# A change to a kernel

A Trainium2 kernel in raw Bass. Each change is traced through the code before it is run; then its result is given, and at the end why.

## The inputs

From the reference program:

~~~python
kernel_name = 'mk_prb_d2_jaxref_r8_25bf72'
~~~

The reference program's inputs, by name, type and shape:

~~~text
L0_attn_x: float32 [4, 256, 512]
L0_attn_Win: float32 [64, 512]
L0_attn_bin: float32 [64]
L0_attn_ln1_w: float32 [4, 64]
L0_attn_ln1_b: float32 [4, 64]
L0_attn_phz_re: float32 [4, 64]
L0_attn_phz_im: float32 [4, 64]
L0_attn_lc_re: float32 [4, 64]
L0_attn_lc_im: float32 [4, 64]
L0_attn_sc_lin: float32 [4, 64]
L0_attn_ln2_w: float32 [4, 64]
L0_attn_ln2_b: float32 [4, 64]
L0_attn_W1: float32 [4, 256, 64]
L0_attn_b1: float32 [4, 256]
L0_attn_W2: float32 [4, 64, 256]
L0_attn_b2: float32 [4, 64]
L0_attn_lnl_w: float32 [64]
L0_attn_lnl_b: float32 [64]
L0_attn_Wout: float32 [512, 64]
L0_attn_bout: float32 [512]
L0_ffn_gate_t: int32 [1792, 512]
L0_ffn_up_t: int32 [1792, 512]
L0_ffn_down_t: int32 [512, 1792]
L0_ffn_gate_s: float32 [1792]
L0_ffn_up_s: float32 [1792]
L0_ffn_down_s: float32 [512]
L1_attn_mask: int32 [512, 512]
L1_attn_weight: float32 [512, 512]
L1_attn_bias: float32 [512]
L1_ffn_U1: float32 [512, 128]
L1_ffn_V1: float32 [128, 2752]
L1_ffn_U2: float32 [1376, 128]
L1_ffn_V2: float32 [128, 512]
L1_ffn_b1: float32 [2752]
L1_ffn_b2: float32 [512]
~~~

## The kernel

This version passes the check below. Parts that the changes do not touch are left out, as marked.

~~~python
from contextlib import ExitStack
import concourse.bass as bass
from concourse import mybir
F32 = mybir.dt.float32
F32R = mybir.dt.float32r
F16 = mybir.dt.float16
BF16 = mybir.dt.bfloat16
I32 = mybir.dt.int32
ALU = mybir.AluOpType
ACT = mybir.ActivationFunctionType
AX = mybir.AxisListType
P = 128
NTOK, D = 1024, 512
NBLK = 2
BT = NTOK // NBLK
TPB = BT // P
KT = D // P
SEQ = 256
SPB = BT // SEQ
DEPTH, DIM, DFF = 4, 64, 256
FH = DFF // P
FF = 1792
FT = FF // P
INTER, RANK = 1376, 128
IT = -(-INTER // P)
MB = 32
QUAD = 32
ROWPARTS = 3
HSCALE = DIM
EPS = 1e-5
FIRST_LOADS = 4
NSTAGE = 5
UNITS = 3
FIRST = 2
RING = 6
DPIECES = 4
EARLY = (("ident", P), ("sign", 1), ("gate_s", FT), ("up_s", FT), ("re", DEPTH), ("im", DEPTH),
         ("lc_p", DEPTH), ("lc_q", DEPTH), ("scl", DEPTH), ("ln1_w", DEPTH), ("ln1_b", DEPTH),
         ("ln2_w", DEPTH), ("ln2_b", DEPTH), ("lnl_w", 1), ("lnl_b", 1), ("b1", DEPTH * FH),
         ("fb_gate", IT), ("fb_up", IT))
LATE = (("win", KT * DIM), ("w2", DEPTH * FH * DIM), ("twocentre", DIM), ("blockones", P))
def columns(parts):
    at, n = {}, 0
    for name, width in parts:
        at[name] = n
        n += width
    return at, n
EARLY_AT, N_EARLY = columns(EARLY)
LATE_AT, N_LATE = columns(LATE)
def chunks_of(total):
    return [(c, min(c + D, total)) for c in range(0, total, D)]
V1_CHUNKS = chunks_of(2 * INTER)
U2_CHUNKS = chunks_of(IT * RANK)
def dense_order():
    dense = []
    for b in range(NBLK):
        for f in range(FT):
            dense += [("gate", b, f), ("up", b, f)]
        for t in range(TPB):
            dense += [("down", b, t, q) for q in range(DPIECES)]
    dense.insert(U1_AT, ("u1", 0))
    dense += [("hidden", 0, i) for i in range(IT)]
    dense += [("attn", 0, 0), ("hidden_end", 0), ("attn", 0, 1), ("zcopy", 0), ("attn", 0, 2),
              ("out", 0, 0), ("out", 0, 1), ("attn", 0, 3), ("u1", 1), ("out", 0, 2), ("out", 0, 3)]
    hidden = [("hidden", 1, i) for i in range(IT)]
    dense += hidden[:2] + [("attn", 1, 0)] + hidden[2:]
    dense += [("attn", 1, 1), ("hidden_end", 1), ("attn", 1, 2), ("zcopy", 1), ("attn", 1, 3)]
    dense += [("out", 1, t) for t in range(TPB)]
    return dense
def chain(b):
    jobs = [[("win", b), ("ln", b)], [("scale", b)]]
    for l in range(DEPTH):
        jobs += [[("t1", b, l)], [("scan", b, l)], [("zhigh", b, l)], [("zlow", b, l)], [("z", b, l), ("ln", b)],
                 [("scale", b)], [("t3", b, l)], [("low", b, l)], [("w1", b, l)], [("wlow", b, l)],
                 [("w2", b, l), ("ln", b)], [("scale", b)]]
    return jobs + [[("tf", b)], [("low", b, DEPTH)], [("wo", b, 0), ("wo", b, 1)], [("wo", b, 2), ("wo", b, 3)]]
def norm_big(layer, b):
    return ([[("stats", layer, b, t)] for t in range(TPB)] + [[("root", layer, b, 0, TPB)]]
            + [[("norm", layer, b, t)] for t in range(TPB)])
def build_order():
    dense = dense_order()
    after = [[] for _ in dense]
    def place(slots, jobs):
        assert len(slots) == len(jobs)
        for at, job in zip(slots, jobs):
            after[int(at)].append((at, job))
# ... lines 87 to 112 left out
    for step, rest in zip(dense, after):
# ... lines 114 to 117 left out
PROLOGUE = (("xt", 0), ("load", 1), ("seed", 0), ("stats", 0), ("root", 0), ("load", 0), ("stats", 1), ("stats", 2),
# ... lines 119 to 123 left out
ACT_NORMS = (3,)
FIRST_DVE = TPB - len(ACT_NORMS)
WORK = {"gate": 4096, "up": 4096, "first": 2048, "down": 1792, "xt": 1024, "yt": 1024, "t1": 1024, "t3": 1024,
        "tf": 1024, "win": 4400, "z": 800, "w1": 2048, "w2": 2600, "wo": 1024, "u1": 6144, "hidden": 4608,
        "hidden_end": 4608, "attn": 6144, "out": 1536}
DRAIN = 2800
EARLY_GROWTHS = 4
WARM = 15
ROOTN = 16
GROWTHS = SEQ.bit_length() - 1
LAG = 3
CODE_LOADS = (("gate", 2, 6), ("up", 2, 6), ("gate", 6, 14), ("up", 6, 14), ("down", 0, 7), ("down", 7, 14))
U1_AT = 85
LOAD_AT = (0, 0, 0, 5.9)
GROW_AT = (0, 0, 0, 1.5, 1.5, 1.5)
LN_AT = (1.9, 2.8, 3.3, 4.2, 6.4, 10.4, 10.8, 12.3, 13)
TABLE_AT = (7.6, 14.9, 24.8, 52.7)
XT_AT = (12.1, 12.4, 13.8, 14.7)
PREP_AT = (0.2, 0.6, 0.8, 0.8)
W1_AT = (15.2, 28.4)
W2_AT = (16.3,)
WOUT_AT = (23.9,)
XBIAS_AT = (18, 43.6)
MASK_AT = (40.7, 45.2, 58, 60.7, 76.7)
# ... lines 148 to 150 left out
CHAIN_AT = ((4.4, 7.4, 9.2, 9.2, 11.1, 11.7, 12.8, 13.6, 15.9, 16.2, 17.4, 18.8, 20, 22.4, 24.9, 24.9, 24.9, 27.2, 29.5, 31.5, 33, 34.5, 35.3, 35.5, 37.2, 40, 41.4, 42.6, 42.9, 42.9, 44.7, 45.9, 47, 47, 49.5, 49.8, 52.1, 53.1, 55.3, 55.3, 57.2, 57.4, 58.8, 60.2, 61.2, 61.2, 64.7, 65.1, 68.3, 68.3, 72.2, 73.7, 74.8, 74.8), (16.3, 18.4, 19.7, 20.6, 20.8, 21.2, 24.8, 26.5, 29.2, 29.3, 31.6, 32.7, 33.4, 34.7, 35.3, 37, 37.5, 38.4, 40, 40.8, 42.8, 42.8, 44.1, 44.1, 46, 48.8, 49.2, 49.7, 50.2, 50.4, 52.1, 53.4, 55.5, 55.7, 58.6, 58.6, 60.4, 62.8, 63, 64.5, 65.6, 65.6, 68.4, 70.6, 72.9, 73.8, 76.6, 76.8, 78, 79.6, 81, 81.6, 84.7, 84.7))
WMASK_AT = (73.4, 87.3, 87.3, 87.9)
W_AT = (83.9, 91.8, 92.2, 94.3)
LN1_AT = ((75.1, 77.7, 77.7, 78.2, 78.7, 80.8, 81.6, 81.6, 81.6, 82.6, 82.6, 82.8, 82.8), (86.7, 95.6, 96.7, 100.9, 101, 101.9, 101.9, 101.9, 103.2, 103.3, 104.8, 104.8, 105.1))
YBIAS_AT = ((102, 108.4, 108.8, 108.8), (111.6, 118.7, 120.2, 123.2))
V2_AT = (96.7,)
def place_psum(order):
    begins, clock = {}, 0
    for step in order:
        begins[step] = clock
        clock += WORK.get(step[0], 0)
    def free_at(key):
        kind, b, *rest = (*key, 0)[:4] if len(key) > 1 else (*key, 0)
        last = {"t1": ("zlow", b, *rest[:1]), "t3": ("low", b, *rest[:1]), "tf": ("low", b, DEPTH),
                "w1": ("wlow", b, *rest[:1]), "attn": ("out", b, *rest[:1]),
                "down": ("down", b, *rest[:1], DPIECES - 1), "hgate": ("hidden", b, *rest[:1]), "xt": ("xl", b, *rest[:1]),
                "hup": ("hidden", b, *rest[:1])}.get(kind, key)
        return begins.get(last, 0) + WORK.get(last[0], 0) + DRAIN
    where, turns, free = {}, [0] * (RING + 2), [0] * RING
    def take(key, bank=None):
        if bank is None:
            bank = min(range(RING), key=lambda i: (free[i], i))
            free[bank] = free_at(key)
        turns[bank] += 1
        where[key] = (bank, turns[bank])
    for f in range(FIRST):
        for kind in ("gate", "up"):
            take((kind, 0, f))
            free[where[kind, 0, f][0]] = begins["first", TPB - 1, f] + DRAIN
    for step in order:
        kind = step[0]
        if kind in ("gate", "up") and step[1] == 0 and step[2] < FIRST:
            continue
        if kind == "xt" and step[1] == 0 and step[2] >= 2:
            take(step, RING + step[2] - 2)
        elif kind in ("xt", "yt", "t1", "t3", "tf", "wo", "maskones", "gate", "up", "u1"):
            take(step)
        elif kind == "down":
# ... lines 189 to 196 left out
        elif kind == "attn":
            take(step, RING + 1 if step[2] == 0 else None)
        elif kind == "hidden_end":
            take(("zsum", step[1]), RING)
    return where
def two_layers(nc: bass.Bass, x, gate, up, down, mask, weight, v1, u2, u1, v2, params, params2, wide64,
# ... lines 203 to 205 left out
    casts = [s[1:] for s in order if s[0] == "cast"]
    ternary = {e: [c for c in casts if c[0] in ("gate", "up") and e == "act"]
               for e in ("act", "dve")}
    general = [c for c in casts if c[0] in ("U1", "V1", "U2", "w", "V2")]
    small = [c for c in casts if c[0] in ("W1", "Wout")]
    source = {"gate": gate, "up": up, "down": down, "mask": mask, "w": weight}
    with ExitStack() as ctx:
        def sb(name, shape, dt=F32, at=ctx):
            return at.enter_context(nc.sbuf_tensor(name, shape, dt))
        def sem(name):
            return ctx.enter_context(nc.semaphore(name))
        def overlay(first, second):
            size = lambda group: sum(w * (2 if dt == F16 else 4) for _, w, dt in group)
            small, large = sorted((first, second), key=size)
            with ExitStack() as s:
                tiles = {n: s.enter_context(nc.sbuf_tensor(n, [P, w], dt)) for n, w, dt in small}
            tiles |= {n: ctx.enter_context(nc.sbuf_tensor(n, [P, w], dt)) for n, w, dt in large}
            return tiles
        X = sb("X", [P, NTOK // P, D])
        XN = sb("XN", [P, TPB, D])
        stage = sb("stage", [P, NSTAGE, D], I32)
        early, late = sb("early", [P, N_EARLY]), sb("late", [P, N_LATE])
        W1h, W1l = sb("W1h", [P, DEPTH * DFF], F16), sb("W1l", [P, DEPTH * DFF], F16)
        Wouth, Woutl = sb("Wouth", [P, D], F16), sb("Woutl", [P, D], F16)
        ones = sb("ones", [P, P], BF16)
        bc = sb("bc", [P, 2, D])
        rowp = sb("rowp", [P, DEPTH + 1, DIM], BF16)
        centre16 = sb("centre16", [P, DIM], F16)
        r0 = overlay([("xh0", KT * BT, F16), ("xl0", KT * BT, F16), ("winp", 2 * KT * DIM, F16),
                      ("w2p", 2 * DEPTH * FH * DIM, F16)],
                     [("yh0", KT * BT, F32R), ("yl0", KT * BT, F32R)])
        r5 = overlay([("xh1", KT * BT, F16), ("xl1", KT * BT, F16)], [("U2h", IT * RANK, F32R)])
        r6 = overlay([(f"xs{b}", BT, F16) for b in range(NBLK)], [("ph", BT, F32R)])
        xs = [r6[f"xs{b}"][:] for b in range(NBLK)]
        r1 = overlay([("gatew", FT * D, F16), ("upw", FT * D, F16)],
                     [("V1h", FT * D // 2, F32R), ("V1l", FT * D // 2, F32R)])
        r2 = overlay([("hidh", FT * BT, F16), ("hidl", FT * BT, F16)],
                     [("yh1", KT * BT, F32R), ("yl1", KT * BT, F32R),
                      ("acth", UNITS * BT, F32R), ("actl", UNITS * BT, F32R)])
        r3 = overlay([("downw", FT * D, F16)],
                     [("V2h", D, F32R), ("V2l", D, F32R), ("zh", BT, F32R), ("zl", BT, F32R),
                      ("bias", 2 * D, F32)])
        U2l = sb("U2l", [P, IT * RANK], F32R)
        mini = []
        for b in range(NBLK):
            mini += [(f"lno{b}", TPB * P, F32), (f"sh{b}", BT, F16), (f"sl{b}", BT, F16),
                     (f"yffh{b}", FH * BT, F16), (f"yffl{b}", FH * BT, F16)]
        r4 = overlay(mini + [("rot", DEPTH * SEQ, F32), ("rot_t", 2 * SEQ, F32),
                             ("fine", DEPTH * 2 * (ROOTN + 1), F32), ("coarse", DEPTH * 2 * (ROOTN + 1), F32),
                             ("turned", 2 * DEPTH * ROOTN, F32), ("prod", DEPTH * 2 * ROOTN, F32)],
                     [("Wh", KT * D, F32R), ("Wl", KT * D, F32R)])
        U1h, U1l = sb("U1h", [P, KT * RANK], F32R), sb("U1l", [P, KT * RANK], F32R)
        silu = sb("silu", [P, UNITS, BT])
        hid = sb("hid", [P, UNITS, BT])
        tmp = sb("tmp", [P, D])
        plow = sb("plow", [P, BT], F32R)
        st = sb("st", [P, TPB, 6])
        nmr = sb("nmr", [P, 2, TPB])
        mv = sb("mv", [P, TPB, 2])
        sq = [sb(f"sq{b}", [P, TPB, DIM + 1]) for b in range(NBLK)]
        wsum = sb("wsum", [P, DEPTH * FH])
        var = [sb(f"var{i}", [P, TPB]) for i in range(NBLK + 1)]
        root = [sb(f"root{i}", [P, TPB]) for i in range(NBLK + 1)]
        powers = sb("powers", [P, 2, TPB])
        pz = sb("pz", [P, 8, DEPTH])
        scan0 = sb("scan0", [P, DEPTH])
        rad = sb("rad", [P, DEPTH])
        warm = sb("warm", [P, 1])
        msum = sb("msum", [P, KT * D // MB])
        m01 = sb("m01", [P, KT * D // MB])
        tile = lambda group, name, a: group[name][:].rearrange("p (a n) -> p a n", a=a)
        winp = r0["winp"][:].rearrange("p (i k d) -> p i k d", i=2, k=KT)
        w2p = r0["w2p"][:].rearrange("p (i l h d) -> p i l h d", i=2, l=DEPTH, h=FH)
        xh = [tile(r0, "xh0", KT), tile(r5, "xh1", KT)]
        xl = [tile(r0, "xl0", KT), tile(r5, "xl1", KT)]
        yh = [tile(r0, "yh0", KT), tile(r2, "yh1", KT)]
        yl = [tile(r0, "yl0", KT), tile(r2, "yl1", KT)]
        codes = {"gate": tile(r1, "gatew", FT), "up": tile(r1, "upw", FT), "down": tile(r3, "downw", FT)}
        hidh, hidl = tile(r2, "hidh", FT), tile(r2, "hidl", FT)
        acth, actl = tile(r2, "acth", UNITS), tile(r2, "actl", UNITS)
        lno = [tile(r4, f"lno{b}", TPB) for b in range(NBLK)]
        sh, sl = ([r4[f"{n}{b}"][:] for b in range(NBLK)] for n in ("sh", "sl"))
# ... lines 288 to 292 left out
        prod = r4["prod"][:].rearrange("p (l a t c) -> p l a t c", l=DEPTH, a=2, c=2)
        Wh, Wl = tile(r4, "Wh", KT), tile(r4, "Wl", KT)
        split = {"U1": (U1h[:], U1l[:]), "V1": (r1["V1h"][:], r1["V1l"][:]),
                 "U2": (r5["U2h"][:], U2l[:]), "V2": (r3["V2h"][:], r3["V2l"][:]),
                 "w": (r4["Wh"][:], r4["Wl"][:]), "W1": (W1h[:], W1l[:]), "Wout": (Wouth[:], Woutl[:])}
        ph, pl = r6["ph"][:], plow[:]
        zh, zl = (r3[n][:] for n in ("zh", "zl"))
        def col(name, i=0, n=1):
            tile, at = (early, EARLY_AT[name]) if name in EARLY_AT else (late, LATE_AT[name])
            return tile[:, at + i:at + i + n]
# ... lines 303 to 305 left out
        DOWN_S, BOUT = range(2)
        bias = tile(r3, "bias", 2)
        banks = [ctx.enter_context(nc.psum_tensor(f"bank{i}", [P, D], F32)) for i in range(RING + 2)]
        hrow = [banks[RING + b][:, 0:TPB * DIM] for b in range(NBLK)]
        h = [hrow[b].rearrange("p (t d) -> p t d", t=TPB) for b in range(NBLK)]
        x_in = [sem(f"x_in{t}") for t in range(NTOK // P)]
        prm_in, late_in, bc_in, row64_in = sem("prm_in"), sem("late_in"), sem("bc_in"), sem("row64_in")
        bias_in = sem("bias_in")
        stage_in = [sem(f"stage_in{i}") for i in range(NSTAGE)]
        full = [sem(f"psum_full{i}") for i in range(RING + 2)]
        dve_chain, pool_chain = sem("dve_chain"), sem("pool_chain")
        xn_ready = sem("xn_ready")
# ... lines 318 to 322 left out
        part_hi, part_lo = sem("part_hi"), sem("part_lo")
# ... lines 324 to 329 left out
        hid_hi, hid_lo = sem("hid_hi"), sem("hid_lo")
# ... lines 331 to 342 left out
        p_hi, p_lo, z_hi, z_lo = sem("p_hi"), sem("p_lo"), sem("z_hi"), sem("z_lo")
# ... lines 344 to 355 left out
        def wait_full(eng, key):
            bank, turn = psum_at[key]
            eng.wait_ge(full[bank], turn)
# ... lines 359 to 380 left out
        def wait_bank(pe, key):
            bank, turn = psum_at[key]
            if turn > 1:
                pe.wait_ge(*released(tenant[bank, turn - 1]))
        def bank_of(key):
            return banks[psum_at[key][0]]
        def full_of(key):
            return full[psum_at[key][0]]
        def landed(eng, cast):
            n = casts.index(cast)
            eng.wait_ge(stage_in[n % NSTAGE], 16 * (n // NSTAGE + 1))
        def wait_codes(eng, *cast):
            for by in codes_ready:
                if cast in ternary[by]:
                    eng.wait_ge(codes_ready[by], ternary[by].index(cast) + 1)
            for i, (kind, first, end) in enumerate(CODE_LOADS):
                if kind == cast[0] and first <= cast[1] < end:
                    eng.wait_ge(codes_in[i], 16)
        def slot(cast):
            return casts.index(cast) % NSTAGE
        def chunk_range(kind, i):
            c0, c1 = {"V1": V1_CHUNKS, "U2": U2_CHUNKS}[kind][i] if kind in ("V1", "U2") else \
                (i * D, (i + 1) * D)
            return c0, c1
        def unit(b, f):
            return b * FT + f
        def unit1(b, i):
            return NBLK * FT + b * IT + i
        rows_of = lambda i: min(P, INTER - i * P)
        ln_count = 2 * DEPTH + 1
        def outer(eng, l, part, work):
            n = [P, ROOTN, ROOTN]
            dst = rot[:, l, :].rearrange("p (a c) -> p a c", a=ROOTN)
            tmp_ = rot_t[:, work, :].rearrange("p (a c) -> p a c", a=ROOTN)
            if part == 2:
                return eng.tensor_tensor(dst, dst, tmp_, ALU.add)
            return eng.tensor_tensor(tmp_ if part else dst, turned[:, part, l, :].unsqueeze(2).to_broadcast(n),
                                     fine[:, l, 0:ROOTN, part].unsqueeze(1).to_broadcast(n), ALU.mult)
        block = ctx.enter_context(nc.Block())
        @block.sync
        def _(sp):
            def load(n):
                kind, i = casts[n]
                if n >= NSTAGE:
# ... lines 425 to 427 left out
                    elif before in general:
                        sp.wait_ge(part_lo, general.index(before) + 1)
                    elif before in small:
                        sp.wait_ge(small_lo, small.index(before) + 1)
# ... lines 432 to 442 left out
                if kind not in ("gate", "up", "down", "mask"):
                    dst = dst.bitcast(F32)
                sp.dma_start(dst, src).then_inc(stage_in[n % NSTAGE], 16)
            sp.dma_start(X[:, 0, 0:D // 2], x[0][:, 0:D // 2]).then_inc(x_in[0], 16)
            for t in range(1, TPB):
# ... lines 448 to 469 left out
        def _(pe):
            def transpose_tile(key, ready, count):
                wait_bank(pe, key)
                pe.wait_ge(ready, count)
                for k in range(KT):
                    mm = pe.transpose(bank_of(key)[:, k * P:(k + 1) * P],
                                      XN[:, key[2], k * P:(k + 1) * P], ident)
                mm.then_inc(full_of(key), 1)
            def three_passes(dst, lhs, rhs, first, last):
                pe.matmul(dst, lhs[0], rhs[0], start=first, stop=False)
                pe.matmul(dst, lhs[0], rhs[1], start=False, stop=False)
                return pe.matmul(dst, lhs[1], rhs[0], start=False, stop=last)
            def low_rank_down(b, i):
                n = unit1(b, i)
                pe.wait_ge(hid_lo, n + 1)
                if i == 0:
                    if b == 0:
                        pe.wait_ge(part_lo, general.index(("U2", 0)) + 1)
                        pe.wait_ge(ln_ready[0], ln_count)
                    else:
                        pe.wait_ge(z_lo, 1)
                if b == 0 and i * RANK // D > 0:
                    pe.wait_ge(part_lo, general.index(("U2", i * RANK // D)) + 1)
                K, c = rows_of(i), slice(i * RANK, (i + 1) * RANK)
                mm = three_passes(banks[RING][:], [w[0:K, c] for w in split["U2"]],
                                  [a[0:K, n % UNITS, :] for a in (acth, actl)], i == 0, i == IT - 1)
                return mm.then_inc(full[RING] if i == IT - 1 else act_used, 1)
            def add_row(b, i, first):
                n = ROWPARTS * QUAD
                pe.matmul(hrow[b], ones[0:n, :], rowp[0:n, i:i + 1, :].to_broadcast([n, TPB, DIM]),
                          start=first, stop=False, skip_group_check=True)
            def gate_up(key, c, f):
                kind, b = key[0:2]
                for k in range(KT):
                    w = codes[kind][:, f, k * P:(k + 1) * P]
                    pe.matmul(bank_of(key)[:, c], w, xh[b][:, k, c], start=(k == 0), stop=False)
                    mm = pe.matmul(bank_of(key)[:, c], w, xl[b][:, k, c], start=False, stop=(k == KT - 1))
                return mm
            def constants():
                pe.matmul(banks[0][:], ones[:], ones[:, 0:1].to_broadcast([P, D]), start=True, stop=True)
# ... lines 510 to 513 left out
            for step in order:
# ... lines 515 to 599 left out
                elif kind in ("gate", "up") and (step[1] > 0 or step[2] >= FIRST):
# ... lines 601 to 603 left out
                    pe.wait_ge(xt_lo, TPB * (b + 1))
                    gate_up(step, slice(0, BT), f).then_inc(full_of(step), 1)
                elif kind == "down":
                    _, b, t, q = step
# ... lines 608 to 611 left out
                    for f in range(edges[q], edges[q + 1]):
                        if t == 0:
                            wait_codes(pe, "down", f)
                            pe.wait_ge(hid_lo, unit(b, f) + 1)
                        for part in (hidh, hidl):
                            mm = pe.matmul(bank_of(key)[:], part[:, f, t * P:(t + 1) * P],
# ... lines 618 to 626 left out
                elif kind == "u1":
                    b = step[1]
                    wait_bank(pe, step)
                    pe.wait_ge(yt_lo, TPB * (b + 1))
                    pe.wait_ge(part_lo, general.index(("U1", 0)) + 1)
                    for k in range(KT):
                        c = slice(k * RANK, (k + 1) * RANK)
# ... lines 634 to 636 left out
                elif kind == "hidden":
                    _, b, i = step
                    if i == 0:
                        pe.wait_ge(p_lo, b + 1)
                    if b == 0:
                        pe.wait_ge(part_lo, general.index(("V1", (INTER + i * P + rows_of(i) - 1) // D)) + 1)
                    for key, off in ((("hgate", b, i), 0), (("hup", b, i), INTER)):
                        wait_bank(pe, key)
                        c = slice(off + i * P, off + i * P + rows_of(i))
                        three_passes(bank_of(key)[0:rows_of(i), :], [w[:, c] for w in split["V1"]],
                                     [ph, pl], True, True).then_inc(full_of(key), 1)
                    if i >= LAG:
                        low_rank_down(b, i - LAG)
# ... lines 650 to 653 left out
                elif kind == "attn":
                    _, b, t = step
                    wait_bank(pe, step)
                    if b == 0:
                        pe.wait_ge(part_lo, general.index(("w", KT - 1)) + 1)
                    if (b, t) == (0, 0):
                        pe.wait_ge(ln_ready[1], ln_count)
# ... lines 661 to 664 left out
                elif kind == "out":
                    _, b, t = step
                    pe.wait_ge(z_lo, b + 1)
                    pe.wait_ge(part_lo, general.index(("V2", 0)) + 1)
                    c = slice(t * P, (t + 1) * P)
                    key = ("attn", b, t)
# ... lines 671 to 673 left out
        def _(act):
            def hidden_hi(n):
                act.wait_ge(hid_ready, n + 1)
                if n < NBLK * FT:
                    if n == FT:
                        wait_full(act, ("down", 0, TPB - 1))
                    act.activation(hidh[:, n % FT, :], hid[:, n % UNITS, :], ACT.Copy).then_inc(hid_hi, 1)
                else:
                    b, i = divmod(n - NBLK * FT, IT)
                    K = rows_of(i)
                    if i >= UNITS:
                        act.wait_ge(act_used, b * (IT - 1) + i - UNITS + 1)
                    act.activation(acth[0:K, n % UNITS, :], hid[0:K, n % UNITS, :],
                                   ACT.Copy).then_inc(hid_hi, 1)
# ... lines 688 to 693 left out
            for step in order:
# ... lines 695 to 706 left out
                elif kind == "xt":
# ... lines 708 to 710 left out
                    c = slice(t * P, (t + 1) * P)
                    act.activation(xh[b][:, :, c], src, ACT.Copy).then_inc(xt_hi, 1)
                elif kind == "winparts":
                    act.wait_ge(late_in, 16)
# ... lines 715 to 728 left out
                elif kind == "yt":
                    _, b, t = step
                    wait_full(act, step)
                    src = bank_of(step)[:].rearrange("p (k n) -> p k n", k=KT)
                    act.activation(yh[b][:, :, t * P:(t + 1) * P], src, ACT.Copy).then_inc(yt_hi, 1)
                elif kind == "ln":
                    b = step[1]
# ... lines 736 to 766 left out
                elif kind == "gate":
                    _, b, f = step
                    n = unit(b, f)
                    if n >= UNITS:
                        act.wait_ge(hid_ready, n - UNITS + 1)
                    wait_full(act, step)
                    act.activation(silu[:, n % UNITS, :], bank_of(step)[:], ACT.Silu,
# ... lines 774 to 778 left out
                elif kind == "u1":
                    wait_full(act, step)
                    act.activation(ph, bank_of(step)[:], ACT.Copy).then_inc(p_hi, 1)
                elif kind == "hidden":
                    _, b, i = step
                    n = unit1(b, i)
                    K = rows_of(i)
                    act.wait_ge(hid_ready, n - UNITS + 1)
                    wait_full(act, ("hgate", b, i))
                    act.activation(silu[0:K, n % UNITS, :], bank_of(("hgate", b, i))[0:K, :], ACT.Silu,
# ... lines 789 to 793 left out
                elif kind == "zcopy":
                    wait_full(act, ("zsum", step[1]))
                    act.activation(zh, banks[RING][:], ACT.Copy).then_inc(z_hi, 1)
            last = NTOK // P - 1
            act.wait_ge(out_ready, last + 1)
            act.dma_start(out[last][:, D // 2:D], X[:, last, D // 2:D]).then_inc(last_done, 16)
        @block.vector
        def _(dve):
            counts = {}
            def emit(ins, signal=dve_chain, hold=True):
                counts[id(signal)] = counts.get(id(signal), 0) + 1
                ins.then_inc(signal, 1)
                if hold:
                    dve.wait_ge(signal, counts[id(signal)])
            def less_mean(rows, total, signal=dve_chain):
                emit(dve.tensor_reduce(total, rows, AX.X, ALU.add))
                emit(dve.scalar_tensor_tensor(out=rows, in0=rows, scalar=float(HSCALE),
                                              in1=total.unsqueeze(2).to_broadcast(list(rows.shape)),
                                              op0=ALU.mult, op1=ALU.subtract), signal)
            emit(dve.memset(ones[:], 1.0 / QUAD), ones_ready)
            mini_norms = [0] * NBLK
            for step in order:
# ... lines 816 to 834 left out
                elif kind == "norm":
# ... lines 836 to 841 left out
                    before = layer * NBLK + b - 1
                    if before >= 0:
                        wait_full(dve, ("yt" if before >= NBLK else "xt", before % NBLK, t))
                    emit(dve.tensor_scalar(XN[:, t, :], X[:, n, :], mv[:, t, 0:1], root[NBLK][:, t:t + 1],
                                           ALU.subtract, ALU.mult), xn_ready)
                elif kind == "offset":
                    t = step[1]
                    dve.wait_ge(root_ready[NBLK], t + 1)
                    emit(dve.tensor_scalar(nmr[:, 1, t:t + 1], mv[:, t, 0:1], root[NBLK][:, t:t + 1], -1.0,
                                           ALU.mult, ALU.mult), offset_ready)
                elif kind == "xl":
                    _, b, t = step
                    dve.wait_ge(xt_hi, b * TPB + t + 1)
                    c = slice(t * P, (t + 1) * P)
                    src = bank_of(("xt", b, t))[:].rearrange("p (k n) -> p k n", k=KT)
                    emit(dve.tensor_tensor(xl[b][:, :, c], src, xh[b][:, :, c], ALU.subtract), xt_lo)
                elif kind == "yt":
                    _, b, t = step
                    dve.wait_ge(yt_hi, b * TPB + t + 1)
                    c = slice(t * P, (t + 1) * P)
                    src = bank_of(step)[:].rearrange("p (k n) -> p k n", k=KT)
                    emit(dve.tensor_tensor(yl[b][:, :, c], src, yh[b][:, :, c].bitcast(F32),
                                           ALU.subtract), yt_lo)
                elif kind == "table" and step[1] == 0:
                    dve.wait_ge(tables_ready, 1)
                    for part in range(3):
                        emit(outer(dve, 0, part, 0), hold=part > 0)
                elif kind == "rows":
                    n = (DEPTH + 1) * DIM
                    raw = tmp[:, 0:n].rearrange("p (l d) -> p l d", d=DIM)
                    dve.wait_ge(row64_in, 16)
                    less_mean(raw, wsum[0:P, 0:DEPTH + 1])
                elif kind == "rowparts":
                    raw = tmp[:, 0:(DEPTH + 1) * DIM].rearrange("p (l d) -> p l d", d=DIM)
                    parts = [slice(i * QUAD, (i + 1) * QUAD) for i in range(ROWPARTS)]
                    whole = slice(0, ROWPARTS * QUAD)
                    emit(dve.tensor_copy(rowp[whole], raw[whole]))
                    emit(dve.tensor_tensor(raw[whole], raw[whole], rowp[whole], ALU.subtract))
                    emit(dve.tensor_copy(rowp[parts[1]], raw[parts[1]]), hold=False)
                    emit(dve.tensor_copy(rowp[parts[2]], raw[parts[2]]))
                    emit(dve.tensor_tensor(raw[parts[2]], raw[parts[2]], rowp[parts[2]], ALU.subtract))
                    emit(dve.tensor_copy(rowp[parts[2]], raw[parts[2]]), row_ready)
                elif kind == "winparts":
                    emit(dve.tensor_copy(winp[:, 0], winT))
                    emit(dve.tensor_tensor(winp[:, 1], winT, winp[:, 0], ALU.subtract), win_parted)
                elif kind == "w2parts":
                    emit(dve.tensor_copy(w2p[:, 0], w2T))
                    emit(dve.tensor_tensor(w2p[:, 1], w2T, w2p[:, 0], ALU.subtract), w2_parted)
                elif kind == "centre":
                    if step[1] == "win":
# ... lines 892 to 904 left out
                elif kind == "scale":
# ... lines 906 to 911 left out
                    else:
                        src = h[b].unsqueeze(2).to_broadcast([P, TPB, 2, DIM])
                        dst = lno[b].rearrange("p t (c d) -> p t c d", c=2)
                        by = root[b][:].unsqueeze(2).unsqueeze(3).to_broadcast([P, TPB, 2, DIM])
                        emit(dve.tensor_tensor(dst, src, by, ALU.mult), ln_ready[b])
                elif kind == "low":
                    b = step[1]
                    dve.wait_ge(y_ready[b], 2 * step[2] + 2 if step[2] < DEPTH else 2 * DEPTH + 1)
                    exact = bank_of(("t3", b, step[2]) if step[2] < DEPTH else ("tf", b))[0:DIM, :]
                    emit(dve.tensor_tensor(xs[b][DIM:P, :], exact, xs[b][0:DIM, :], ALU.subtract), low_ready[b])
                elif kind == "zlow":
                    _, b, l = step
                    dve.wait_ge(scan_hi[b], l + 1)
                    emit(dve.tensor_tensor(sl[b], bank_of(("t1", b, l))[:], sh[b], ALU.subtract), z_ready[b])
                elif kind == "wlow":
                    _, b, l = step
                    for half in range(FH):
                        dve.wait_ge(ff_exact[b], FH * l + half + 1)
                        emit(dve.tensor_tensor(yffl[b][:, half, :], bank_of(("w1", b, l, half))[:],
                                               yffh[b][:, half, :], ALU.subtract), ff_ready[b])
                elif kind == "scan":
                    _, b, l = step
# ... lines 934 to 947 left out
                elif kind == "cast" and step[1:] in small:
                    n = small.index(step[1:])
                    c0, c1 = chunk_range(*step[1:])
                    hi, lo = split[step[1]]
                    dve.wait_ge(small_hi, n + 1)
                    emit(dve.scalar_tensor_tensor(out=lo[:, c0:c1], in0=stage[:, slot(step[1:]), :].bitcast(F32),
                                                  scalar=float(HSCALE), in1=hi[:, c0:c1], op0=ALU.mult,
                                                  op1=ALU.subtract), small_lo)
                elif kind == "cast" and step[1:] not in ternary["act"]:
                    _, what, i = step
                    landed(dve, step[1:])
                    c0, c1 = chunk_range(what, i)
                    src = stage[:, slot(step[1:]), 0:c1 - c0]
                    if what in codes:
                        emit(dve.tensor_copy(codes[what][:, i, :], src), codes_ready["dve"])
                    elif what == "mask":
                        nb = D // MB
                        emit(dve.tensor_reduce(msum[:, i * nb:(i + 1) * nb],
                                               src.rearrange("p (a n) -> p a n", n=MB), AX.X, ALU.add),
                             masked)
                    else:
                        src = src.bitcast(F32)
                        if what == "V1":
                            wait_full(dve, ("up", 1, 2 * i + 1))
                        if what == "U2":
                            wait_full(dve, ("up", 1, FT - 1))
                        if what == "V2":
                            wait_full(dve, ("down", 1, TPB - 1))
                        if what == "w":
                            dve.wait_ge(w_masked, i + 1)
                        hi = split[what][0]
                        emit(dve.tensor_copy(hi[:, c0:c1], src), part_hi)
                elif kind == "maskones":
                    wait_full(dve, step)
                    emit(dve.tensor_scalar(m01[:], bank_of(step)[:, 0:KT * D // MB], 0.0, None,
                                           ALU.is_gt), mask_on)
                elif kind == "up":
                    _, b, f = step
                    n = unit(b, f)
                    if n >= UNITS:
                        dve.wait_ge(hid_lo, n - UNITS + 1)
                    dve.wait_ge(silu_ready, n + 1)
                    wait_full(dve, step)
                    emit(dve.scalar_tensor_tensor(out=hid[:, n % UNITS, :], in0=bank_of(step)[:],
                                                  scalar=col("up_s", f), in1=silu[:, n % UNITS, :],
                                                  op0=ALU.mult, op1=ALU.mult), hid_ready)
                elif kind == "down" and step[3] == DPIECES - 1:
                    _, b, t, _ = step
                    n = b * TPB + t
                    wait_full(dve, ("down", b, t))
                    if n == 0:
                        dve.wait_ge(bc_in, 16)
                    if t == 0:
                        dve.wait_ge(x_biased, TPB * (b + 1))
                    whole = bank_of(("down", b, t))[:]
                    emit(dve.tensor_tensor(whole, whole, bc[:, DOWN_S, :], ALU.mult))
                    emit(dve.tensor_tensor(X[:, n, :], X[:, n, :], whole, ALU.add), down_read)
                elif kind == "wo":
                    _, b, t = step
                    n = b * TPB + t
                    wait_full(dve, step)
                    dve.wait_ge(x_biased, TPB * (b + 1))
                    emit(dve.scalar_tensor_tensor(out=X[:, n, :], in0=bank_of(step)[:], scalar=1.0 / HSCALE,
                                                  in1=X[:, n, :], op0=ALU.mult, op1=ALU.add), wo_added[b])
                elif kind == "u1":
                    dve.wait_ge(p_hi, step[1] + 1)
                    emit(dve.tensor_tensor(pl, bank_of(step)[:], ph.bitcast(F32), ALU.subtract), p_lo)
                elif kind == "hidden":
                    _, b, i = step
                    n = unit1(b, i)
                    K = rows_of(i)
                    key = ("hup", b, i)
                    dve.wait_ge(hid_lo, n - UNITS + 1)
                    dve.wait_ge(silu_ready, n + 1)
                    wait_full(dve, key)
                    emit(dve.scalar_tensor_tensor(out=hid[0:K, n % UNITS, :], in0=bank_of(key)[0:K, :],
                                                  scalar=col("fb_up", i)[0:K, :],
                                                  in1=silu[0:K, n % UNITS, :],
                                                  op0=ALU.add, op1=ALU.mult), hid_ready)
                elif kind == "zcopy":
                    dve.wait_ge(z_hi, step[1] + 1)
                    emit(dve.tensor_tensor(zl, banks[RING][:], zh.bitcast(F32), ALU.subtract), z_lo)
                elif kind == "out":
                    _, b, t = step
                    n = b * TPB + t
                    dve.wait_ge(y_biased, n + 1)
                    wait_full(dve, ("attn", b, t))
                    emit(dve.tensor_tensor(X[:, n, :], X[:, n, :], bank_of(("attn", b, t))[:],
                                           ALU.add), out_ready)
        @block.gpsimd
        def _(pool):
            done = [0]
            def link(ins):
                done[0] += 1
                ins.then_inc(pool_chain, 1)
                pool.wait_ge(pool_chain, done[0])
            link(pool.memset(powers[:, 0, :], -0.5))
            link(pool.memset(powers[:, 1, :], 0.5))
            for b in range(NBLK):
                pool.memset(sq[b][:, :, DIM:DIM + 1], EPS * HSCALE ** 2).then_inc(eps_ready, 1)
            for start in (fine, coarse):
                link(pool.memset(start[:, :, 0, 0:1], 1.0))
                link(pool.memset(start[:, :, 0, 1:2], 0.0))
            rooted = [0] * NBLK + [0]
            def inverse_root(i, t=0, n=TPB):
                rooted[i] += 1
                pool.wait_ge(var_ready[i], rooted[i])
                pool.tensor_tensor(root[i][:, t:t + n], var[i][:, t:t + n], powers[:, 0, t:t + n],
                                   ALU.pow).then_inc(root_ready[i], 1)
            for step in order:
                kind = step[0]
                if kind == "seed" and step[1] == 0:
                    re, im = col("re", 0, DEPTH), col("im", 0, DEPTH)
                    s2, whole, inv, size, zero, re1, im1, c1 = (pz[:, i, :] for i in range(8))
                    pool.wait_ge(prm_in, 16)
                    link(pool.tensor_tensor(s2, re, re, ALU.mult))
                    link(pool.tensor_tensor(c1, im, im, ALU.mult))
                    link(pool.tensor_tensor(s2, s2, c1, ALU.add))
                    link(pool.tensor_scalar(zero, s2, 0.0, None, ALU.is_equal))
                    link(pool.tensor_tensor(whole, s2, zero, ALU.add))
# ... lines 1068 to 1075 left out
                elif kind == "seed":
                    link(pool.tensor_tensor(scan0[:], fine[:, :, 1, 0], col("lc_p", 0, DEPTH), ALU.mult))
                    link(pool.tensor_scalar(c1, col("lc_q", 0, DEPTH), col("sign"), None, ALU.mult))
                    link(pool.tensor_tensor(c1, fine[:, :, 1, 1], c1, ALU.mult))
                    link(pool.tensor_tensor(scan0[:], scan0[:], c1, ALU.add))
                elif kind == "grow":
                    half, i = divmod(step[1], GROWTHS // 2)
# ... lines 1083 to 1131 left out
                        if b == 1:
                            pool.wait_ge(xn_act, t + 1)
                        pool.tensor_tensor(X[:, n, :], X[:, n, :], bc[:, BOUT, :],
                                           ALU.add).then_inc(x_biased, 1)
                elif kind == "ybias":
                    n = step[1] * TPB + step[2]
                    if n == 0:
                        pool.wait_ge(bias_in, 16)
                        link(pool.tensor_tensor(bias[:, 0, :], bias[:, 0, :], bias[:, 1, :], ALU.add))
                    pool.wait_ge(xn_ready, FIRST_DVE + n + 1)
                    pool.tensor_tensor(X[:, n, :], X[:, n, :], bias[:, 0, :], ALU.add).then_inc(y_biased, 1)
                elif kind == "up":
                    n = unit(step[1], step[2])
                    pool.wait_ge(hid_hi, n + 1)
                    pool.tensor_tensor(hidl[:, n % FT, :], hid[:, n % UNITS, :], hidh[:, n % FT, :],
                                       ALU.subtract).then_inc(hid_lo, 1)
                elif kind == "hidden":
                    n = unit1(step[1], step[2])
                    K = rows_of(step[2])
                    pool.wait_ge(hid_hi, n + 1)
                    pool.tensor_tensor(actl[0:K, n % UNITS, :], hid[0:K, n % UNITS, :],
                                       acth[0:K, n % UNITS, :].bitcast(F32), ALU.subtract).then_inc(hid_lo, 1)
                elif kind == "wmask":
                    cast, nb = ("w", step[1]), D // MB
                    landed(pool, cast)
                    pool.wait_ge(mask_on, 1)
                    on = m01[:, cast[1] * nb:(cast[1] + 1) * nb].unsqueeze(2).to_broadcast([P, nb, MB])
                    blocks = stage[:, slot(cast), :].bitcast(F32).rearrange("p (a n) -> p a n", n=MB)
                    pool.tensor_tensor(blocks, blocks, on, ALU.mult).then_inc(w_masked, 1)
                elif kind == "cast" and step[1:] in general:
                    n = general.index(step[1:])
                    c0, c1 = chunk_range(*step[1:])
                    hi, lo = split[step[1]]
                    pool.wait_ge(part_hi, n + 1)
                    pool.tensor_tensor(lo[:, c0:c1], stage[:, slot(step[1:]), 0:c1 - c0].bitcast(F32),
                                       hi[:, c0:c1].bitcast(F32), ALU.subtract).then_inc(part_lo, 1)
def kernel(**inputs):
    import numpy as np
    import concourse.bacc as bacc
    from concourse.bass_utils import run_bass_kernel_spmd
    a = {k: np.asarray(v) for k, v in inputs.items()}
    A = {k[8:]: v for k, v in a.items() if k.startswith("L0_attn_")}
    tern = {k[7:]: v for k, v in a.items() if k.startswith("L0_ffn_")}
    low = {k[7:]: v for k, v in a.items() if k.startswith("L1_ffn_")}
    def tiles(m, n):
        return np.ascontiguousarray(m.reshape(n, P).T)
    def both(m):
        return np.concatenate([m.T, m.T])
    def inter(m):
        padded = np.zeros(IT * P, m.dtype)
        padded[:INTER] = m
        return tiles(padded, IT)
    eye = np.eye(DIM, dtype=np.float32)
    parts = {
        "ident": np.eye(P, dtype=np.float32),
        "blockones": np.kron(np.eye(P // MB), np.ones((MB, MB))).astype(np.float32),
        "twocentre": HSCALE * np.concatenate([eye, eye]) - np.float32(HSCALE / DIM),
        "sign": np.repeat(np.array([[1.0], [-1.0]], np.float32), DIM, axis=0),
        "gate_s": tiles(tern["gate_s"], FT), "up_s": tiles(tern["up_s"], FT),
        "ln1_w": both(A["ln1_w"]), "ln1_b": both(A["ln1_b"]),
        "re": both(A["phz_re"]), "im": both(A["phz_im"]),
# ... lines 1193 to 1200 left out
    }
    u2 = np.zeros((IT * P, RANK), np.float32)
    u2[:INTER] = low["U2"]
    def codes_in(m):
        return m.reshape(FT, P, KT, P).transpose(0, 3, 2, 1).reshape(FT, P, D)
    arrays = {
        "x": a["L0_attn_x"].reshape(NTOK // P, P, D),
        "gate": codes_in(tern["gate_t"]), "up": codes_in(tern["up_t"]),
        "down": tern["down_t"].T.reshape(FT, P, D),
        "mask": a["L1_attn_mask"].T.reshape(KT, P, D),
        "weight": a["L1_attn_weight"].T.reshape(KT, P, D),
        "v1": low["V1"],
        "u2": u2.reshape(IT, P, RANK).transpose(1, 0, 2).reshape(P, IT * RANK),
        "u1": low["U1"].reshape(KT, P, RANK).transpose(1, 0, 2).reshape(P, KT * RANK),
        "v2": low["V2"],
        "params": np.concatenate([parts[n] for n, _ in EARLY], axis=1),
        "params2": np.concatenate([parts[n] for n, _ in LATE], axis=1),
        "wide64": np.tile(np.concatenate([A["W1"].transpose(2, 0, 1).reshape(DIM, DEPTH * DFF),
# ... lines 1219 to 1224 left out
    for name, value in arrays.items():
        value = np.ascontiguousarray(value)
        feeds[f"in_{name}"] = value
        args.append(nc.dram_tensor(f"in_{name}", value.shape, mybir.dt.from_np(value.dtype),
                                   kind="ExternalInput").ap())
    out = nc.dram_tensor("out_x", (NTOK // P, P, D), F32, kind="ExternalOutput").ap()
# ... lines 1231 to 1234 left out
~~~

## The check

Each version is built for the chip and then run in the instruction-level simulator with its race detector on. The run must end, and the outputs must be finite and agree with the reference within bounds. A version can fail by a data race, a semaphore race, a deadlock, NaN or inf, wrong values, a read of memory that it has not written, or a refusal by the build. The simulator fills memory that was never written with NaN and refuses most reads of bytes that still belong to an earlier tile.

## Change 1, to the kernel above

~~~diff
--- before.py
+++ after.py
@@ -2,7 +2,6 @@
 import concourse.bass as bass
 from concourse import mybir
 F32 = mybir.dt.float32
-F32R = mybir.dt.float32r
 F16 = mybir.dt.float16
 BF16 = mybir.dt.bfloat16
 I32 = mybir.dt.int32
@@ -233,19 +232,19 @@
         centre16 = sb("centre16", [P, DIM], F16)
         r0 = overlay([("xh0", KT * BT, F16), ("xl0", KT * BT, F16), ("winp", 2 * KT * DIM, F16),
                       ("w2p", 2 * DEPTH * FH * DIM, F16)],
-                     [("yh0", KT * BT, F32R), ("yl0", KT * BT, F32R)])
-        r5 = overlay([("xh1", KT * BT, F16), ("xl1", KT * BT, F16)], [("U2h", IT * RANK, F32R)])
-        r6 = overlay([(f"xs{b}", BT, F16) for b in range(NBLK)], [("ph", BT, F32R)])
+                     [("yh0", KT * BT, F16), ("yl0", KT * BT, F16)])
+        r5 = overlay([("xh1", KT * BT, F16), ("xl1", KT * BT, F16)], [("U2h", IT * RANK, F16)])
+        r6 = overlay([(f"xs{b}", BT, F16) for b in range(NBLK)], [("ph", BT, F16)])
         xs = [r6[f"xs{b}"][:] for b in range(NBLK)]
         r1 = overlay([("gatew", FT * D, F16), ("upw", FT * D, F16)],
-                     [("V1h", FT * D // 2, F32R), ("V1l", FT * D // 2, F32R)])
+                     [("V1h", FT * D // 2, F16), ("V1l", FT * D // 2, F16)])
         r2 = overlay([("hidh", FT * BT, F16), ("hidl", FT * BT, F16)],
-                     [("yh1", KT * BT, F32R), ("yl1", KT * BT, F32R),
-                      ("acth", UNITS * BT, F32R), ("actl", UNITS * BT, F32R)])
+                     [("yh1", KT * BT, F16), ("yl1", KT * BT, F16),
+                      ("acth", UNITS * BT, F16), ("actl", UNITS * BT, F16)])
         r3 = overlay([("downw", FT * D, F16)],
-                     [("V2h", D, F32R), ("V2l", D, F32R), ("zh", BT, F32R), ("zl", BT, F32R),
+                     [("V2h", D, F16), ("V2l", D, F16), ("zh", BT, F16), ("zl", BT, F16),
                       ("bias", 2 * D, F32)])
-        U2l = sb("U2l", [P, IT * RANK], F32R)
+        U2l = sb("U2l", [P, IT * RANK], F16)
         mini = []
         for b in range(NBLK):
             mini += [(f"lno{b}", TPB * P, F32), (f"sh{b}", BT, F16), (f"sl{b}", BT, F16),
@@ -253,12 +252,12 @@
         r4 = overlay(mini + [("rot", DEPTH * SEQ, F32), ("rot_t", 2 * SEQ, F32),
                              ("fine", DEPTH * 2 * (ROOTN + 1), F32), ("coarse", DEPTH * 2 * (ROOTN + 1), F32),
                              ("turned", 2 * DEPTH * ROOTN, F32), ("prod", DEPTH * 2 * ROOTN, F32)],
-                     [("Wh", KT * D, F32R), ("Wl", KT * D, F32R)])
-        U1h, U1l = sb("U1h", [P, KT * RANK], F32R), sb("U1l", [P, KT * RANK], F32R)
+                     [("Wh", KT * D, F16), ("Wl", KT * D, F16)])
+        U1h, U1l = sb("U1h", [P, KT * RANK], F16), sb("U1l", [P, KT * RANK], F16)
         silu = sb("silu", [P, UNITS, BT])
         hid = sb("hid", [P, UNITS, BT])
         tmp = sb("tmp", [P, D])
-        plow = sb("plow", [P, BT], F32R)
+        plow = sb("plow", [P, BT], F16)
         st = sb("st", [P, TPB, 6])
         nmr = sb("nmr", [P, 2, TPB])
         mv = sb("mv", [P, TPB, 2])
@@ -860,7 +859,7 @@
                     dve.wait_ge(yt_hi, b * TPB + t + 1)
                     c = slice(t * P, (t + 1) * P)
                     src = bank_of(step)[:].rearrange("p (k n) -> p k n", k=KT)
-                    emit(dve.tensor_tensor(yl[b][:, :, c], src, yh[b][:, :, c].bitcast(F32),
+                    emit(dve.tensor_tensor(yl[b][:, :, c], src, yh[b][:, :, c],
                                            ALU.subtract), yt_lo)
                 elif kind == "table" and step[1] == 0:
                     dve.wait_ge(tables_ready, 1)
@@ -1011,7 +1010,7 @@
                                                   in1=X[:, n, :], op0=ALU.mult, op1=ALU.add), wo_added[b])
                 elif kind == "u1":
                     dve.wait_ge(p_hi, step[1] + 1)
-                    emit(dve.tensor_tensor(pl, bank_of(step)[:], ph.bitcast(F32), ALU.subtract), p_lo)
+                    emit(dve.tensor_tensor(pl, bank_of(step)[:], ph, ALU.subtract), p_lo)
                 elif kind == "hidden":
                     _, b, i = step
                     n = unit1(b, i)
@@ -1026,7 +1025,7 @@
                                                   op0=ALU.add, op1=ALU.mult), hid_ready)
                 elif kind == "zcopy":
                     dve.wait_ge(z_hi, step[1] + 1)
-                    emit(dve.tensor_tensor(zl, banks[RING][:], zh.bitcast(F32), ALU.subtract), z_lo)
+                    emit(dve.tensor_tensor(zl, banks[RING][:], zh, ALU.subtract), z_lo)
                 elif kind == "out":
                     _, b, t = step
                     n = b * TPB + t
@@ -1150,7 +1149,7 @@
                     K = rows_of(step[2])
                     pool.wait_ge(hid_hi, n + 1)
                     pool.tensor_tensor(actl[0:K, n % UNITS, :], hid[0:K, n % UNITS, :],
-                                       acth[0:K, n % UNITS, :].bitcast(F32), ALU.subtract).then_inc(hid_lo, 1)
+                                       acth[0:K, n % UNITS, :], ALU.subtract).then_inc(hid_lo, 1)
                 elif kind == "wmask":
                     cast, nb = ("w", step[1]), D // MB
                     landed(pool, cast)
@@ -1164,7 +1163,7 @@
                     hi, lo = split[step[1]]
                     pool.wait_ge(part_hi, n + 1)
                     pool.tensor_tensor(lo[:, c0:c1], stage[:, slot(step[1:]), 0:c1 - c0].bitcast(F32),
-                                       hi[:, c0:c1].bitcast(F32), ALU.subtract).then_inc(part_lo, 1)
+                                       hi[:, c0:c1], ALU.subtract).then_inc(part_lo, 1)
 def kernel(**inputs):
     import numpy as np
     import concourse.bacc as bacc
~~~

### Trace

**Step 1. The diff in order.**
- The name `F32R` is deleted.
- r0: `yh0`, `yl0` become F16 (over `xh0`, `xl0`, `winp`, `w2p`).
- r5: `U2h` F16 (over `xh1`, `xl1`). r6: `ph` F16 (over `xs0`, `xs1`).
- r1: `V1h`, `V1l` F16, widths still `FT * D // 2` (over `gatew`, `upw`).
- r2: `yh1`, `yl1`, `acth`, `actl` F16 (over `hidh`, `hidl`).
- r3: `V2h`, `V2l`, `zh`, `zl` F16; `bias` stays F32 (over `downw`). `U2l` F16.
- r4: `Wh`, `Wl` F16 (over the mini tensors). `U1h`, `U1l`, `plow` F16.
- Five subtractions (yt, u1, zcopy, hidden on Pool, general cast on Pool) lose `.bitcast(F32)`.
- No semaphore, PSUM bank or loop is altered.

**Step 2. Operands.** Can each engine take them? The matmul operands of `three_passes` become F16 on both sides, as the gate/up pair already is. VectorE reads one PSUM input (`bank_of(step)`) and one SBUF input and writes F16 to SBUF; the narrow-write rule concerns PSUM outputs only. Pool reads `stage` and `hi`, both SBUF, so no PSUM access appears. Without the bitcast, the second input is read at its own 2-byte dtype, matching the tensor that was written. The printed operands are legal.

**Step 3. Precision.** Does F16 lose too much? `hi` keeps 11 significant bits and `lo` takes the rounded remainder, so the sum holds about 22 bits while `lo` stays normal. For a weight near 0.02 the remainder is about 1e-5 and falls into F16's subnormals, with absolute error near 3e-8. Normalised activations are a few units. Nothing here points to a bound failure, though the actual magnitudes of `hid` are input data and stay open.

**Step 4. How overlays lay out bytes.** `overlay` allocates the smaller group, releases it, then allocates the larger at the same base. Each group is packed from that base. Halving the width of members moves every later member downwards. Total SBUF use does not grow, so no space sum is needed.

**Step 5. r0.** `KT * BT` F16 is 4096 bytes. Now `yh0` covers 0..4095 (`xh0`) and `yl0` 4096..8191 (`xl0`). Formerly `yh0` alone covered both. The block 0 y tiles follow layer 1 normalisation, whose `root` spans all `TPB` tiles, hence all down work of block 0 and its gate/up reads. Closed.

**Step 6. r5 and r6.** `U2h` is 1408 × 2 = 2816 bytes, inside `xh1` (4096 bytes). Its cast has `wait_full(dve, ("up", 1, FT - 1))`, and the last reader of `xh1` among gate/up is up(1,13). `ph` shrinks to 1024 bytes and lies over `xs0` only, a subset of its old span. Both close.

**Step 7. r2.** `yh1` 0..4095, `yl1` 4096..8191, `acth` 8192..11263, `actl` 11264..14335: all inside `hidh` (14336 bytes). `acth` is written after hidden(0,0) produced its gate bank, and PE issues hidden after every down(1,·). The tensor page states that matmuls start and complete in program order, so `hidh` has been read. `yh1` needs the normalisation of all four tiles of block 1, which needs the down results. The members remain disjoint. Closed.

**Step 8. r4.** `Wh` is 0..4095 and `Wl` 4096..8191. Per block, `lno` 2048 + `sh` 1024 + `sl` 1024 + `yffh` 2048 + `yffl` 2048 = 8192 bytes, so both now lie over block 0's mini tensors, all of them the old `Wh` span. The hi write precedes the lo write through `part_hi`. `Wl` therefore trades a later region for one that `Wh` already had to wait for. Closed.

**Step 9. r3.** V2 and z shrink to 1024 bytes each and `bias` moves from 8192..12287 (down f = 8..11) to 4096..8191 (f = 4..7). V2's cast waits for down(1,3). The wait before the bias DMA is left out, so this one remains undetermined.

**Step 10. r1, old layout.** `gatew` is 14 × 512 × 2 = 14336 bytes, 1024 per f; `upw` starts at 14336. Old `V1h` was 3584 × 4 = 14336, exactly `gatew`; old `V1l` was exactly `upw`. A chunk of 512 columns took 2048 bytes, f = 2i and 2i+1. That is what `wait_full(dve, ("up", 1, 2 * i + 1))` protects: both gate and up codes at those f have been read.

**Step 11. r1, new layout.** `V1h` is 3584 × 2 = 7168 bytes, f = 0..6 of `gatew`. `V1l` starts at 7168, f = 7..13 of `gatew`, not in `upw`. `V1_CHUNKS` over 2752 columns gives six chunks, the last 2560..2752.
- Hi chunk i covers gate f = i, read before up(1,2i+1). Closed.
- Lo chunk 0: bytes 7168..8191, gate f = 7. DVE waited only for up(1,1); gate(1,7) comes later.
- Lo chunk 3: gate f = 10; the wait is up(1,7).
- Lo chunk 5: bytes 12288..12671, gate f = 12; the wait is up(1,11), and PE's very next gate is gate(1,12).

**Step 12. Does anything else hold the lo write back?** The Pool branch has only `pool.wait_ge(part_hi, n + 1)`, then writes `lo[:, c0:c1]`. `part_hi` follows DVE's copy, released by up(1,2i+1). On PE, `gate_up` reads `codes[kind][:, f, ...]` for block 1; `wait_codes` looks at code loads and casts, `xt_lo` at x; neither concerns V1. For chunk 5, its own wait does not stop PE from running gate(1,12) while DVE copies and Pool subtracts. An earlier chunk might be chained before its gate read through `hid_lo` and bank releases, which would replace codes by V1 remainders; that would be wrong data rather than safety.

**Step 13. Placement.** The cast positions are in the left-out part of `build_order`. Only casts placed behind the last block 1 gates could hide this; the per-chunk wait 1, 3, ..., 11 is written for casts interleaved with those gates. The printed synchronisation gives no order for lo chunk 5 against gate(1,12).

**Step 14. Weighing.** First comes the unordered Pool write of `V1l` into `gatew` f = 7..12 against PE's block 1 gate reads, reported by the race detector. Wrong hidden values would follow from the same overlap. The moved `bias` is a lesser, undecided risk. The forecast is a data race.

Verdict before the run: it fails with a data race (chance of passing: 5 in 100).

### Result

The version read memory that it had not written, or went out of bounds.

~~~text
RuntimeError: Attempt to read data for sbuf tensor gatew (id: 33) accessed memory that's potentially conflicting with
  - V1l (line 220, 
~~~

## Trying a fix

Step 11 found this: the `gatew` (id: 33) and `V1l` (line 220) of the message are its pair, met at a gate read after the overlap was written; the text is cut there. A repair must return `V1l` to `upw`, where the existing per-chunk wait suffices.

~~~diff
--- before.py
+++ after.py
@@ -238,5 +238,5 @@
         xs = [r6[f"xs{b}"][:] for b in range(NBLK)]
         r1 = overlay([("gatew", FT * D, F16), ("upw", FT * D, F16)],
-                     [("V1h", FT * D // 2, F16), ("V1l", FT * D // 2, F16)])
+                     [("V1h", FT * D, F16), ("V1l", FT * D // 2, F16)])
         r2 = overlay([("hidh", FT * BT, F16), ("hidl", FT * BT, F16)],
                      [("yh1", KT * BT, F16), ("yl1", KT * BT, F16),
~~~

`V1h` now takes 14336 bytes, so `V1l` starts at `upw`. Hi and lo chunk i lie over gate and up f = i, both read before up(1, 2i+1). The group takes 21504 bytes, within the codes' 28672, so SBUF does not grow. Open risks that the early stop may have hidden are the moved `bias`, whose DMA wait is left out, and F16 remainders against the bounds. Both look moderate. Chance of passing: 82 in 100.

The patched version passed the check.

The run confirms that the wider `V1h` clears the refused read, and that the moved `bias` and the F16 remainders pass this check; the patched version was not run on a chip. The patch cures the fault, and gives up only the compact `V1h`: the casts write 2752 of its 7168 columns. "A repair must return `V1l` to `upw`" is too strong: a wait for gate(1, 7 + i) before each chunk would order the writes too, but the casts would also have to stand late enough in the order. DVE and Pool do work that PE needs to reach that gate, so the wait alone could deadlock (not run; the cast positions are left out).

## Why change 1 failed

The deciding rule comes from the check: most reads of bytes that another tensor now holds are refused under the earlier name, even when the overwrite is ordered before the read. Before the change `V1l` lay exactly on `upw`, so the wait for up(1, 2i+1) covered both halves of chunk i. A chip would be harmed (not run): the code shows PE could take V1 remainders as gate codes.

The trace in hindsight. Steps 10 to 12 reached the cause, and their byte counts hold on recount. The wrong turn is in step 12: "that would be wrong data rather than safety". It assumed that a write ordered before the gate read could give only wrong values, though the check also refuses such a read.

The early chunks deserved the weight that went to chunk 5. Pool's V1 write stands in its queue with its `hid_lo` increments. DVE's up step waits `dve.wait_ge(hid_lo, n - UNITS + 1)`, and PE waits in `wait_bank`. So a lo chunk 0 placed soon after its wait is likely finished before gate(1,7), which gives an ordered overwrite followed by a read, not two unordered accesses. The cast positions are left out and the message is cut, so the chunk that was met first is not shown. Steps 12 and 13 rested the missing order on chunk 5, the one least sure to be overwritten in time, and step 14 then ranked the race first for all of f = 7..12.

Step 9's moved `bias` stands in the patched version too, which passed the check.

To carry over. When a dtype change shrinks tensors in an overlay, recompute each member's offset and test every chunk against the wait that guards it. Where neither the wait nor anything else orders the overwrite after the old tensor's last read, ask whether the overwrite is ordered before that read (a refused read) or unordered with it (a race).
